# A change to a kernel

A Trainium2 kernel in raw Bass. Each change is traced through the code before it is run; then its result is given, and at the end why.

## The inputs

From the reference program:

~~~python
kernel_name = 'mk_flamingo_gated_d1_seqx_r8_60ec2d'
~~~

The reference program's inputs, by name, type and shape:

~~~text
x: float32 [32, 56, 256]
ctx_2048: float32 [32, 1500, 256]
mask_BxS2_bk0: bool [32, 1500]
g_xattn: float32 [1]
g_ffn: float32 [1]
L0_ffn_W1: float32 [1024, 256]
L0_ffn_W2: float32 [256, 1024]
L0_ffn_W3: float32 [1024, 256]
~~~

## The kernel

This version passes the check below. Lines that stand in the diff are not repeated here, as marked.

~~~python
from contextlib import ExitStack
import concourse.bass as bass
import concourse.mybir as mybir
ALU = mybir.AluOpType
ACT = mybir.ActivationFunctionType
AX = mybir.AxisListType
F32 = mybir.dt.float32
F32R = mybir.dt.float32r
BF16 = mybir.dt.bfloat16
U8 = mybir.dt.uint8
U32 = mybir.dt.uint32
P = 128
B, S, D = 32, 56, 256
M = 1500
# ... lines 15 to 26 stand in the diff
CH = M // NCH
MC = -(-M // P)
MFULL = M // P
MTAIL = M - MFULL * P
MPAD = MC * P
ROUND = 4
ROUNDS = MC // ROUND
SCALE = 1.0 / 16.0
# ... lines 35 to 43 stand in the diff
        def sb(name, shape, dt):
            return ctx.enter_context(nc.sbuf_tensor(name, shape, dt))
        def bank(name):
# ... lines 47 to 55 stand in the diff
        weights_t = sb("weights_t", [P, MC, P], F32)
        q_t = sb("q_t", [P, KD, P], F32)
        norm1 = sb("norm1", [P, D], F32)
        norm2 = sb("norm2", [P, D], F32)
        ht_hi = sb("ht_hi", [P, 2 * KD * GT], F32R)
        ht_lo = sb("ht_lo", [P, 2 * KD * GT], F32R)
        w13_hi = sb("w13_hi", [P, 2, KD, H], F32R)
# ... lines 63 to 72 stand in the diff
        chunk_max = sb("chunk_max", [P, NCH], F32)
        neg_max = sb("neg_max", [P, 1], F32)
        row_sum = sb("row_sum", [P, 1], F32)
        mask_any = sb("mask_any", [P, 1], F32)
        valid = sb("valid", [P, 1], F32)
        inv_sum = sb("inv_sum", [P, 1], F32)
        coef = sb("coef", [P, 1], F32)
        stats = sb("stats", [P, 2, 6], F32)
        mean_var = sb("mean_var", [P, 2, 2], F32)
        var_eps = sb("var_eps", [P, 2], F32)
        minus_half = sb("minus_half", [P, 2], F32)
# ... lines 84 to 99 stand in the diff
        rest_x_loaded = sem("rest_x_loaded")
# ... lines 101 to 107 stand in the diff
        half_set = sem("half_set")
        gates_ready = sem("gates_ready")
        w13_hi_ready = sem("w13_hi_ready")
        w13_lo_ready = sem("w13_lo_ready")
        butterflies = sem("butterflies")
        folded = sem("folded")
        w2_hi_ready = sem("w2_hi_ready")
        w2_lo_ready = sem("w2_lo_ready")
        stats_done = sem("stats_done")
        moments_ready = sem("moments_ready")
        var_eps_ready = sem("var_eps_ready")
        rstd_ready = sem("rstd_ready")
        norm1_ready = sem("norm1_ready")
        norm2_ready = sem("norm2_ready")
        q_turned = sem("q_turned")
        q_ready = sem("q_ready")
        bias_ready = sem("bias_ready")
        scores_ready = sem("scores_ready")
        masked = sem("masked")
        neg_max_ready = sem("neg_max_ready")
        mask_any_ready = sem("mask_any_ready")
        valid_ready = sem("valid_ready")
        inv_sum_ready = sem("inv_sum_ready")
        coef_ready = sem("coef_ready")
        weights_ready = sem("weights_ready")
        weights_turned = sem("weights_turned")
        weights_t_ready = sem("weights_t_ready")
        read_ready = sem("read_ready")
        x2_ready = sem("x2_ready")
        h_turned = sem("h_turned")
        ht_hi_ready = sem("ht_hi_ready")
        ht_lo_ready = sem("ht_lo_ready")
        gate_ready = sem("gate_ready")
        tanh_ready = sem("tanh_ready")
        gated_ready = sem("gated_ready")
        lin_ready = sem("lin_ready")
        hid_ready = sem("hid_ready")
        hid_hi_ready = sem("hid_hi_ready")
        hid_lo_ready = sem("hid_lo_ready")
        down_ready = sem("down_ready")
        out_ready = sem("out_ready")
        stored = sem("stored")
        def turn(j, n):
# ... lines 151 to 164 stand in the diff
                value = spare[engine.engine]
            engine.wait_ge(*once)
            engine.wait_ge(semaphore, value)
        spare = {e.engine: e.alloc_register(name="waited_for") for e in (nc.vector, nc.gpsimd)}
        x_pairs = x.rearrange("(p b s) d -> b s p d", b=2, s=S)
        out_pairs = out.rearrange("(p b s) d -> b s p d", b=2, s=S)
        block = ctx.enter_context(nc.Block())
        @block.sync
        def _(sp):
            sp.dma_start(const_sb[:, :, :], consts).then_inc(consts_loaded, 16)
# ... lines 175 to 225 stand in the diff
            def make_bias(p):
                wait_apart(pool, (half_set, 1), mask_loaded, 16 * p + 16)
# ... lines 228 to 234 stand in the diff
                pool.tensor_tensor(rstd[:, :], var_eps[:, :], minus_half[:, :], ALU.pow)\
# ... lines 236 to 260 stand in the diff
                for j in range(GROUP):
                    step(GROUP * g + j, j, g - 1)
            for j in range(GROUP):
                step(PAIRS - GROUP + j, j, GROUPS - 2, last=j == GROUP - 1)
            for i in range(KH):
                hid_low(GROUPS - 1, i)
        @block.scalar
        def _(act):
            def copy_q(t, bank_):
                act.wait_ge(q_turned, t + 1)
                act.activation(q_t[:, :, :].rearrange("p k t -> p (k t)"), bank_[:, 0:KD * P], ACT.Copy)\
                    .then_inc(q_ready, 1)
            def ht_high(p, j, parity):
                act.wait_ge(h_turned, p + 1)
                act.activation(ht_slice(ht_hi, parity, j), turned_h(turn(j + 1, 0)), ACT.Copy)\
# ... lines 276 to 286 stand in the diff
                    act.dma_start(out_pairs[b, :, bass.ds(GROUP * G, GROUP), :],
                                  tokens[HALF * b:HALF * b + S, bass.ds(GROUP * G, GROUP), :])\
                        .then_inc(stored, 16)
            def copy_weights(p, j, r):
                act.wait_ge(weights_turned, ROUNDS * p + r + 1)
                act.activation(weights_t[:, ROUND * r:ROUND * r + ROUND, :].rearrange("p c t -> p (c t)"),
                               turn(j, 2 + r)[:, :], ACT.Copy).then_inc(weights_t_ready, 1)
            def fold_high():
# ... lines 295 to 315 stand in the diff
                copy_weights(p, j, 0)
                if todo:
# ... lines 318 to 337 stand in the diff
            store(GROUPS - 1)
            act.wait_ge(stored, 32 * GROUPS)
        @block.tensor
        def _(pe):
            def turn_q(t, bank_):
                pe.wait_ge(norm1_ready, t + 1)
                for k in range(KD):
                    mm = pe.transpose(bank_[:, k * P:(k + 1) * P], norm1[:, k * P:(k + 1) * P], ident)
                mm.then_inc(q_turned, 1)
            def turn_h(p, bank_):
                pe.wait_ge(norm2_ready, p + 1)
                for k in range(KD):
                    mm = pe.transpose(bank_[:, k * P:(k + 1) * P], norm2[:, k * P:(k + 1) * P], ident)
                mm.then_inc(h_turned, 1)
            def scores(p, j, first=False):
                pe.wait_ge(q_ready, p + 1)
                for b in range(2):
                    pe.wait_ge(keys_loaded[2 * (j % 2) + b], 8 * p + 16 - 8 * (j % 2))
                for n in range(NCH):
                    if not first:
                        pe.wait_ge(masked, NCH * p - NCH + n + 1)
                    for k in range(KD):
                        for b in range(2):
                            keys = keys_t[:, 2 * (j % 2) + b, k * M + n * CH:k * M + (n + 1) * CH]
                            mm = pe.matmul(score_bank[n][HALF * b:HALF * b + HALF, 0:CH],
# ... lines 363 to 374 stand in the diff
                    for c in range(ROUND):
# ... lines 376 to 386 stand in the diff
                    n = P if c < MFULL else MTAIL
# ... lines 388 to 472 stand in the diff
                                  ALU.subtract, ALU.mult).then_inc(done, 1)
            def tile_of(p):
                return tokens[:, bass.ds(p, 1), :].rearrange("p a d -> p (a d)")
            def mask_and_max(p):
                for n in range(NCH):
                    if n == 0:
                        dve.wait_ge(bias_ready, p + 1)
                    wait_apart(dve, (pads_zero, 2), scores_ready, NCH * p + n + 1)
                    at = slice(n * CH, (n + 1) * CH)
                    dve.tensor_tensor_reduce(weights[:, at], score_bank[n][:, 0:CH], bias[:, at], SCALE, LOWEST,
                                             ALU.add, ALU.max, chunk_max[:, n:n + 1]).then_inc(masked, 1)
                dve.wait_ge(masked, NCH * p + NCH)
                dve.tensor_reduce(neg_max[:, :], chunk_max[:, :], AX.X, ALU.max, negate=True)\
                    .then_inc(neg_max_ready, 1)
            def any_key(p):
                dve.wait_ge(mask_loaded, 16 * p + 16)
                dve.tensor_reduce(mask_any[:, :], mask_bits[:, :], AX.X, ALU.max)\
                    .then_inc(mask_any_ready, 1)
                dve.wait_ge(mask_any_ready, p + 1)
                dve.tensor_scalar(valid[:, :], mask_any[:, :], 1.0, None, ALU.min).then_inc(valid_ready, 1)
            def ht_low(p, j, parity):
                dve.wait_ge(ht_hi_ready, p + 1)
                hi = ht_slice(ht_hi, parity, j).bitcast(F32)
                dve.tensor_tensor(ht_slice(ht_lo, parity, j), turned_h(turn(j + 1, 0)), hi, ALU.subtract)\
# ... lines 497 to 534 stand in the diff
                dve.wait_ge(valid_ready, p + 1)
# ... lines 536 to 587 stand in the diff
                finish(GROUPS - 1, q)
def kernel(x, ctx_2048, mask_BxS2_bk0, g_xattn, g_ffn, L0_ffn_W1, L0_ffn_W2, L0_ffn_W3):
    import numpy as np
    import concourse.bacc as bacc
    from concourse.bass_utils import run_bass_kernel_spmd
    mem = np.ascontiguousarray(ctx_2048)
    w1, w3, w2 = (np.ascontiguousarray(w) for w in (L0_ffn_W1, L0_ffn_W3, L0_ffn_W2))
    def by_width(w):
        return w.T.reshape(KD, P, H).transpose(1, 0, 2)
    h = np.array([[1.0]], np.float32)
    while h.shape[0] < P:
        h = np.block([[h, h], [h, -h]])
    arrays = {
        "x": np.ascontiguousarray(x).reshape(B * S, D),
        "mem_rows": np.ascontiguousarray(mem[:, :MFULL * P].reshape(B, MFULL, P, D).transpose(0, 2, 1, 3))
        .reshape(B, P, MFULL * D),
        "mem_tail": np.ascontiguousarray(mem[:, MFULL * P:]),
        "mem_t": np.ascontiguousarray(mem.reshape(B, M, KD, P).transpose(0, 3, 2, 1)).reshape(B, P, KD * M),
        "mask": np.ascontiguousarray(mask_BxS2_bk0).view(np.uint8).view(np.uint32),
        "g_xattn": np.ascontiguousarray(g_xattn),
        "g_ffn": np.ascontiguousarray(g_ffn),
        "w13": np.ascontiguousarray(np.stack([by_width(w1), by_width(w3)], 1)).reshape(P, 2 * KD * H),
        "w2": np.ascontiguousarray(w2.T.reshape(KH, P, D).transpose(1, 0, 2)).reshape(P, KH * D),
        "consts": np.stack([h, np.eye(P, dtype=np.float32)], 1).astype(np.float32),
    }
    nc = bacc.Bacc("TRN2", target_bir_lowering=False, num_devices=1)
    args = [nc.dram_tensor(name, a.shape, mybir.dt.from_np(a.dtype), kind="ExternalInput").ap()
            for name, a in arrays.items()]
    out = nc.dram_tensor("out", (B * S, D), F32, kind="ExternalOutput").ap()
    gated_block(nc, *args, out)
    r = run_bass_kernel_spmd(nc, [arrays], core_ids=[0])
    return r.results[0]["out"].reshape(B, S, D)
~~~

## The check

Each version is built for the chip and then run in the instruction-level simulator with its race detector on. The run must end, and the outputs must be finite and agree with the reference within bounds. A version can fail by a data race, a semaphore race, a deadlock, NaN or inf, wrong values, a read of memory that it has not written, or a refusal by the build. The simulator fills memory that was never written with NaN and refuses most reads of bytes that still belong to an earlier tile.

## Change 1, to the kernel above

~~~diff
--- before.py
+++ after.py
@@ -15,12 +15,10 @@
 H = 1024
 HALF = 64
 PAIRS = B // 2
-GROUP = 4
+GROUP = 2
 GROUPS = PAIRS // GROUP
-PT = 2 * S
-GT = GROUP * PT
-HP = HALF + S
-HG = GROUP * HP
+GT = GROUP * P
+FIRST = 4
 KD = D // P
 KH = H // P
 NCH = 3
@@ -35,9 +33,8 @@
 NEG = 1e30
 EPS = 1e-5
 LOWEST = -3.0e38
-UP = [[0, 1, 2], [3, 4, 5], [6, 7], []]
-DOWN = [[], [], [], [1, 2, 3]]
-DOWN_LATE = [[], [], [0], []]
+UP = [[0, 1, 2], [4, 5, 6, 7]]
+UP_LATE = [[3], []]
 def gated_block(nc, x, mem_rows, mem_tail, mem_t, mask, g_xattn, g_ffn, w13, w2, consts, out):
     ctx = ExitStack()
     with ctx:
@@ -47,9 +44,9 @@
             return ctx.enter_context(nc.psum_tensor(name, [P, 512], F32))
         def sem(name):
             return ctx.enter_context(nc.semaphore(name))
-        tokens = sb("tokens", [P, PAIRS + 2, D], F32)
+        tokens = sb("tokens", [P, PAIRS, D], F32)
         keys_t = sb("keys_t", [P, 4, KD * M], F32)
-        rows = sb("rows", [P, 2, MC * D], F32)
+        rows = sb("rows", [P, 4, MC * D], F32)
         mask_bits = sb("mask_bits", [P, M // 4], U32)
         bias = sb("bias", [P, M], BF16)
         weights = sb("weights", [P, MPAD], F32)
@@ -63,10 +60,10 @@
         w13_lo = sb("w13_lo", [P, 2, KD, H], F32R)
         w2_hi = sb("w2_hi", [P, KH, D], F32R)
         w2_lo = sb("w2_lo", [P, KH, D], F32R)
-        hid_hi = sb("hid_hi", [P, KH * HG + HALF - S], F32R)
-        hid_lo = sb("hid_lo", [P, KH * HG + HALF - S], F32R)
+        hid_hi = sb("hid_hi", [P, KH, GT], F32R)
+        hid_lo = sb("hid_lo", [P, KH, GT], F32R)
         hid = sb("hid", [P, 2, GT], F32)
-        gated = sb("gated", [P, GT], F32)
+        gated = sb("gated", [P, 2, GT], F32)
         const_sb = sb("const_sb", [P, 2, P], F32)
         gates = sb("gates", [P, 2], F32)
         gates_tanh = sb("gates_tanh", [P, 2], F32)
@@ -84,16 +81,18 @@
         rstd = sb("rstd", [P, 2], F32)
         hadamard = const_sb[:, 0, :]
         ident = const_sb[:, 1, :]
-        stage = rows[:, :, :].rearrange("p a n -> p (a n)")
-        stage13 = stage[:, 0:2 * KD * H]
+        stage = rows[:, 2:4, :].rearrange("p a n -> p (a n)")
+        stage13 = [stage[:, n * KD * H:(n + 1) * KD * H] for n in range(2)]
         stage2 = stage[:, 2 * KD * H:2 * KD * H + KH * D]
-        butterfly_out = stage13[:, 0:KH * D].rearrange("p (a d) -> p a d", a=KH)
+        w2_space = [stage2, stage13[0], stage13[1], stage13[0]]
+        butterfly_out = w2_space[3].rearrange("p (a d) -> p a d", a=KH)
         score_bank = [bank(f"score_bank{n}") for n in range(NCH)]
         read_bank = bank("read_bank")
         turn_bank = [bank("turn_bank0"), bank("turn_bank1")]
-        gate_bank = bank("gate_bank")
-        lin_bank = bank("lin_bank")
-        down_bank = [gate_bank, lin_bank]
+        hidden_bank = bank("hidden_bank")
+        down_bank = bank("down_bank")
+        fold_bank = [hidden_bank, down_bank]
+        up_bank = [(score_bank[0], score_bank[1]), (score_bank[2], hidden_bank)]
         consts_loaded = sem("consts_loaded")
         gates_loaded = sem("gates_loaded")
         first_x_loaded = sem("first_x_loaded")
@@ -101,7 +100,7 @@
         w13_loaded = sem("w13_loaded")
         w2_loaded = sem("w2_loaded")
         keys_loaded = [sem(f"keys_loaded{i}") for i in range(4)]
-        rows_loaded = [sem(f"rows_loaded{i}") for i in range(2)]
+        rows_loaded = [sem(f"rows_loaded{i}") for i in range(4)]
         mask_loaded = sem("mask_loaded")
         pads_zero = sem("pads_zero")
         rest_zero = sem("rest_zero")
@@ -151,14 +150,13 @@
             return turn_bank[(5 * j + n) % 2]
         def ht_slice(tile, parity, j):
             view = tile[:, bass.ds(parity * (KD * GT), KD * GT)].rearrange("p (k t) -> p k t", k=KD)
-            return view[:, :, j * PT:(j + 1) * PT].rearrange("p k (b s) -> p k b s", b=2)
-        def tile_columns(tile, i):
-            at = tile[:, i * HG:i * HG + 1]
-            return bass.AP(at.tensor, at.offset, [at.ap[0], [HP, GROUP], [HALF, 2], [1, S]])
-        def columns(run):
-            return run.rearrange("p (q b s) -> p q b s", q=GROUP, b=2)
+            return view[:, :, j * P:(j + 1) * P]
         def turned_h(bank_):
-            return bank_[:, 0:KD * P].rearrange("p (k b s) -> p k b s", k=KD, b=2)[:, :, :, 0:S]
+            return bank_[:, 0:KD * P].rearrange("p (k t) -> p k t", k=KD)
+        def moments_count(t):
+            if isinstance(t, int) and t >= PAIRS - 1:
+                return PAIRS + t
+            return 2 * t + 2
         def wait_apart(engine, once, semaphore, value):
             if not isinstance(value, int):
                 engine.reg_mov(spare[engine.engine], value)
@@ -175,51 +173,58 @@
             sp.dma_start(gates[:, 0:1], g_xattn.partition_broadcast(P)).then_inc(gates_loaded, 16)
             sp.dma_start(gates[:, 1:2], g_ffn.partition_broadcast(P)).then_inc(gates_loaded, 16)
             sp.wait_ge(pads_zero, 1)
-            for b in range(2):
-                sp.dma_start(tokens[HALF * b:HALF * b + S, 0:GROUP, :], x_pairs[b, :, 0:GROUP, :])\
-                    .then_inc(first_x_loaded, 16)
-            sp.dma_start(stage13, w13).then_inc(w13_loaded, 16)
-            sp.dma_start(stage2, w2).then_inc(w2_loaded, 16)
+            def load_x(first, end, done):
+                for b in range(2):
+                    sp.dma_start(tokens[HALF * b:HALF * b + S, first:end, :], x_pairs[b, :, first:end, :])\
+                        .then_inc(done, 16)
             def load_keys(p, parity):
                 for b in range(2):
                     sp.dma_start(keys_t[:, 2 * parity + b, :], mem_t[2 * p + b])\
                         .then_inc(keys_loaded[2 * parity + b], 16)
-            def load_rows(p):
+            def load_rows(p, parity):
                 for b in range(2):
-                    sp.dma_start(rows[:, b, 0:MFULL * D], mem_rows[2 * p + b])\
-                        .then_inc(rows_loaded[b], 16)
-                    sp.dma_start(rows[0:MTAIL, b, MFULL * D:MC * D], mem_tail[2 * p + b])\
-                        .then_inc(rows_loaded[b], 16)
+                    slot = 2 * parity + b
+                    sp.dma_start(rows[:, slot, 0:MFULL * D], mem_rows[2 * p + b])\
+                        .then_inc(rows_loaded[slot], 16)
+                    sp.dma_start(rows[0:MTAIL, slot, MFULL * D:MC * D], mem_tail[2 * p + b])\
+                        .then_inc(rows_loaded[slot], 16)
             def load_mask(p):
                 bits = mask[bass.ds(2 * p, 2), :]
                 src = bass.AP(bits.tensor, bits.offset, [[M // 4, 2], [0, HALF], [1, M // 4]])
                 sp.dma_start(mask_bits[:, :], src).then_inc(mask_loaded, 16)
-            load_mask(0)
-            load_keys(0, 0)
-            load_keys(1, 1)
-            sp.wait_ge(rest_zero, 1)
-            for b in range(2):
-                sp.dma_start(tokens[HALF * b:HALF * b + S, GROUP:PAIRS, :], x_pairs[b, :, GROUP:PAIRS, :])\
-                    .then_inc(rest_x_loaded, 16)
-            sp.wait_ge(w13_lo_ready, 2)
-            sp.wait_ge(folded, KH // 2)
-            load_rows(0)
-            def after(p, parity):
+            def next_mask(p):
                 sp.wait_ge(bias_ready, p + 1)
                 sp.wait_ge(mask_any_ready, p + 1)
                 load_mask(p + 1)
+            def next_keys(p, parity):
                 sp.wait_ge(scores_ready, NCH * p + NCH)
                 load_keys(p + 2, parity)
+            def next_rows(p, parity):
                 sp.wait_ge(read_ready, p + 1)
-                load_rows(p + 1)
-            with sp.Fori(0, PAIRS // 2 - 1) as i:
-                after(2 * i, 0)
+                load_rows(p + 2, parity)
+            def after(p, parity):
+                next_mask(p)
+                next_keys(p, parity)
+                next_rows(p, parity)
+            load_x(0, FIRST, first_x_loaded)
+            load_mask(0)
+            load_keys(0, 0)
+            sp.dma_start(stage[:, 0:2 * KD * H], w13).then_inc(w13_loaded, 16)
+            sp.dma_start(stage2, w2).then_inc(w2_loaded, 16)
+            load_rows(0, 0)
+            next_mask(0)
+            load_keys(1, 1)
+            sp.wait_ge(folded, KH // 2)
+            load_rows(1, 1)
+            next_keys(0, 0)
+            sp.wait_ge(rest_zero, 1)
+            load_x(FIRST, PAIRS, rest_x_loaded)
+            next_rows(0, 0)
+            with sp.Fori(0, PAIRS // 2 - 2) as i:
                 after(2 * i + 1, 1)
-            sp.wait_ge(bias_ready, PAIRS - 1)
-            sp.wait_ge(mask_any_ready, PAIRS - 1)
-            load_mask(PAIRS - 1)
-            sp.wait_ge(read_ready, PAIRS - 1)
-            load_rows(PAIRS - 1)
+                after(2 * i + 2, 0)
+            after(PAIRS - 3, 1)
+            next_mask(PAIRS - 2)
         @block.gpsimd
         def _(pool):
             pool.memset(minus_half[:, :], -0.5).then_inc(half_set, 1)
@@ -228,7 +233,7 @@
                 pool.tensor_scalar(bias[:, :], mask_bits[:, :].bitcast(U8), -1.0, NEG,
                                    ALU.add, ALU.mult).then_inc(bias_ready, 1)
             def make_rstd(t):
-                wait_apart(pool, (half_set, 1), moments_ready, 2 * t + 2)
+                wait_apart(pool, (half_set, 1), moments_ready, moments_count(t))
                 pool.tensor_scalar(var_eps[:, :], mean_var[:, :, 1], EPS, None, ALU.add)\
                     .then_inc(var_eps_ready, 1)
                 pool.wait_ge(var_eps_ready, t + 1)
@@ -236,25 +241,22 @@
                     .then_inc(rstd_ready, 1)
             def hid_low(G, i):
                 pool.wait_ge(hid_hi_ready, KH * G + i + 1)
-                pool.tensor_tensor(tile_columns(hid_lo, i), columns(hid[:, i % 2, :]),
-                                   tile_columns(hid_hi, i).bitcast(F32), ALU.subtract)\
-                    .then_inc(hid_lo_ready, 1)
+                pool.tensor_tensor(hid_lo[:, i, :], hid[:, i % 2, :], hid_hi[:, i, :].bitcast(F32),
+                                   ALU.subtract).then_inc(hid_lo_ready, 1)
             def step(p, j, G, last=False):
+                if G is not None:
+                    for i in UP[j]:
+                        hid_low(G, i)
                 if not last:
                     pool.wait_ge(masked, NCH * p + NCH)
                     make_bias(p + 1)
                 if G is not None:
-                    for i in UP[j]:
+                    for i in UP_LATE[j]:
                         hid_low(G, i)
                 make_rstd(p + 1)
             make_rstd(0)
             make_bias(0)
-            pool.memset(tokens[:, GROUP:PAIRS + 2, :], 0.0).then_inc(rest_zero, 1)
-            for t in (hid_hi, hid_lo):
-                gaps = t[:, S:KH * HG + HALF - S].bitcast(F32)
-                gaps = bass.AP(gaps.tensor, gaps.offset, [gaps.ap[0], [HP, KH * GROUP], [1, HALF - S]])
-                pool.memset(gaps, 0.0).then_inc(rest_zero, 1)
-                pool.memset(t[:, KH * HG:KH * HG + HALF - S].bitcast(F32), 0.0).then_inc(rest_zero, 1)
+            pool.memset(tokens[:, FIRST:PAIRS, :], 0.0).then_inc(rest_zero, 1)
             for j in range(GROUP):
                 step(j, j, None)
             with pool.Fori(1, GROUPS - 1) as g:
@@ -276,11 +278,11 @@
                     .then_inc(ht_hi_ready, 1)
             def tanh(G, i):
                 act.wait_ge(gate_ready, KH * G + i + 1)
-                act.activation(gated[:, :], gate_bank[:, 0:GT], ACT.Tanh, scale=0.5).then_inc(tanh_ready, 1)
+                act.activation(gated[:, i % 2, :], up_bank[i % 2][0][:, 0:GT], ACT.Tanh, scale=0.5)\
+                    .then_inc(tanh_ready, 1)
             def hid_high(G, i):
                 act.wait_ge(hid_ready, KH * G + i + 1)
-                act.activation(tile_columns(hid_hi, i), columns(hid[:, i % 2, :]), ACT.Copy)\
-                    .then_inc(hid_hi_ready, 1)
+                act.activation(hid_hi[:, i, :], hid[:, i % 2, :], ACT.Copy).then_inc(hid_hi_ready, 1)
             def store(G):
                 act.wait_ge(out_ready, GROUP * G + GROUP)
                 for b in range(2):
@@ -295,21 +297,25 @@
                 for n in range(KH // 2):
                     act.wait_ge(folded, n + 1)
                     act.activation(w2_hi[:, 2 * n:2 * n + 2, :].rearrange("p a d -> p (a d)"),
-                                   down_bank[n % 2][:, :], ACT.Copy, scale=1.0 / 32.0).then_inc(w2_hi_ready, 1)
-            def step(p, j, G, parity, before=None):
+                                   fold_bank[n % 2][:, :], ACT.Copy, scale=1.0 / 32.0).then_inc(w2_hi_ready, 1)
+            def split_w13():
+                for n in range(2):
+                    act.wait_ge(w13_loaded, 16)
+                    act.activation(w13_hi[:, n, :, :].rearrange("p k h -> p (k h)"), stage13[n], ACT.Copy)\
+                        .then_inc(w13_hi_ready, 1)
+            def step(p, j, G, before=None, last=False):
                 if before is not None:
                     ht_high(p - 1, (j - 1) % GROUP, before)
-                copy_q(p + 1, turn(j, 1))
+                if not last:
+                    copy_q(p + 1, turn(j, 1))
                 todo = list(UP[j]) if G is not None else []
-                if todo:
+                if j == 1 and todo:
                     tanh(G, todo[0])
                 act.wait_ge(neg_max_ready, p + 1)
                 act.activation(weights[:, 0:M], weights[:, 0:M], ACT.Exp, bias=neg_max[:, 0:1], scale=1.0,
                                accum_out=row_sum[:, 0:1]).then_inc(weights_ready, 1)
-                if before is None:
-                    fold_high()
                 for n, i in enumerate(todo):
-                    if n:
+                    if n or j == 0:
                         tanh(G, i)
                     if n < len(todo) - 1:
                         hid_high(G, i)
@@ -318,20 +324,29 @@
                     hid_high(G, todo[-1])
                 copy_weights(p, j, 1)
                 copy_weights(p, j, 2)
+                if before is None:
+                    split_w13()
+                    fold_high()
+                if G is not None:
+                    for i in UP_LATE[j]:
+                        tanh(G, i)
+                        hid_high(G, i)
             act.wait_ge(gates_loaded, 32)
             act.activation(gates_tanh[:, :], gates[:, :], ACT.Tanh).then_inc(gates_ready, 1)
             copy_q(0, turn_bank[0])
-            act.wait_ge(w13_loaded, 16)
-            for n in range(2):
-                act.activation(w13_hi[:, n, :, :].rearrange("p k h -> p (k h)"),
-                               stage13[:, n * KD * H:(n + 1) * KD * H], ACT.Copy).then_inc(w13_hi_ready, 1)
             for j in range(GROUP):
-                step(j, j, None, 0, before=0 if j else None)
-            with act.Fori(1, GROUPS) as g:
-                for j in range(GROUP):
-                    step(GROUP * g + j, j, g - 1, g % 2, before=g % 2 if j else (g + 1) % 2)
-                store(g - 1)
+                step(j, j, None, before=0 if j else None)
+            step(GROUP, 0, 0, before=0)
+            step(GROUP + 1, 1, 0, before=1)
+            with act.Fori(2, GROUPS - 1) as g:
+                step(GROUP * g, 0, g - 1, before=(g + 1) % 2)
+                store(g - 2)
+                step(GROUP * g + 1, 1, g - 1, before=g % 2)
+            step(PAIRS - 2, 0, GROUPS - 2, before=GROUPS % 2)
+            store(GROUPS - 3)
+            step(PAIRS - 1, 1, GROUPS - 2, before=(GROUPS - 1) % 2, last=True)
             ht_high(PAIRS - 1, GROUP - 1, (GROUPS - 1) % 2)
+            store(GROUPS - 2)
             for i in range(KH):
                 tanh(GROUPS - 1, i)
                 hid_high(GROUPS - 1, i)
@@ -363,12 +378,12 @@
                                            q_t[:, k, HALF * b:HALF * b + HALF], keys,
                                            start=k == 0, stop=k == KD - 1)
                     mm.then_inc(scores_ready, 1)
-            def turn_weights(p, j, before):
+            def turn_weights(p, j, before, last):
                 pe.wait_ge(weights_ready, p + 1)
                 for r in range(ROUNDS):
                     if r == 0 and before:
                         pe.wait_ge(ht_lo_ready, p)
-                    if r == 1:
+                    if r == 1 and not last:
                         pe.wait_ge(q_ready, p + 2)
                     if r == 2:
                         pe.wait_ge(weights_t_ready, ROUNDS * p + 1)
@@ -376,11 +391,11 @@
                         at = (ROUND * r + c) * P
                         mm = pe.transpose(turn(j, 2 + r)[:, c * P:(c + 1) * P], weights[:, at:at + P], ident)
                     mm.then_inc(weights_turned, 1)
-            def readout(p, first=False):
+            def readout(p, j, first=False):
                 if not first:
                     pe.wait_ge(x2_ready, p)
                 for b in range(2):
-                    pe.wait_ge(rows_loaded[b], 32 * p + 32)
+                    pe.wait_ge(rows_loaded[2 * (j % 2) + b], 16 * p + 32 - 16 * (j % 2))
                 for c in range(MC):
                     if c % ROUND == 0:
                         pe.wait_ge(weights_t_ready, ROUNDS * p + c // ROUND + 1)
@@ -388,85 +403,89 @@
                     for b in range(2):
                         mm = pe.matmul(read_bank[HALF * b:HALF * b + HALF, 0:D],
                                        weights_t[0:n, c, HALF * b:HALF * b + HALF],
-                                       rows[0:n, b, c * D:(c + 1) * D], start=c == 0, stop=c == MC - 1)
+                                       rows[0:n, 2 * (j % 2) + b, c * D:(c + 1) * D], start=c == 0, stop=c == MC - 1)
                 mm.then_inc(read_ready, 1)
-            def up(G, i, parity, first=False):
+            def up(G, i, parity):
                 if i == 0:
                     pe.wait_ge(ht_lo_ready, GROUP * G + GROUP)
                     pe.wait_ge(w13_lo_ready, 2)
-                for m, bank_ in enumerate((gate_bank, lin_bank)):
-                    if i == 0 and first:
-                        pe.wait_ge(w2_lo_ready, KH // 2)
-                    elif i == 0:
-                        pe.wait_ge(out_ready, GROUP * G - 1 + m)
-                    elif m == 0:
-                        pe.wait_ge(gated_ready, KH * G + i)
-                    else:
-                        pe.wait_ge(hid_ready, KH * G + i)
+                if i >= 2:
+                    pe.wait_ge(hid_ready, KH * G + i - 1)
+                for m in range(2):
                     n = 0
                     for k in range(KD):
                         for w, h in ((w13_hi, ht_hi), (w13_hi, ht_lo), (w13_lo, ht_hi)):
                             rhs = h[:, bass.ds(parity * (KD * GT) + k * GT, GT)]
-                            mm = pe.matmul(bank_[:, 0:GT], w[:, m, k, i * P:(i + 1) * P], rhs,
+                            mm = pe.matmul(up_bank[i % 2][m][:, 0:GT],
+                                           w[:, m, k, i * P:(i + 1) * P], rhs,
                                            start=n == 0, stop=n == 3 * KD - 1)
                             n += 1
                     mm.then_inc((gate_ready, lin_ready)[m], 1)
-            def down(G, q):
-                if q == 0:
-                    pe.wait_ge(rest_zero, 5)
-                if q < 2:
-                    pe.wait_ge(hid_lo_ready, KH * G + KH)
-                else:
-                    pe.wait_ge(out_ready, GROUP * G + q - 1)
+            def down(G, q, first=False):
+                pe.wait_ge(hid_lo_ready, KH * G + KH)
+                if not first:
+                    pe.wait_ge(out_ready, GROUP * G + q)
                 n = 0
                 for i in range(KH):
                     for h, w in ((hid_hi, w2_hi), (hid_hi, w2_lo), (hid_lo, w2_hi)):
-                        at = i * HG + q * HP
-                        mm = pe.matmul(down_bank[q % 2][:, 0:D], h[:, at:at + P], w[:, i, :], start=n == 0,
-                                       stop=n == 3 * KH - 1)
+                        mm = pe.matmul(down_bank[:, 0:D], h[:, i, q * P:(q + 1) * P], w[:, i, :],
+                                       start=n == 0, stop=n == 3 * KH - 1)
                         n += 1
                 mm.then_inc(down_ready, 1)
-            def step(p, j, G, parity, before=True, first_ffn=False):
+            def fold():
+                pe.wait_ge(butterflies, 6)
+                for n in range(KH // 2):
+                    if n >= 2:
+                        pe.wait_ge(w2_lo_ready, n - 1)
+                    pe.matmul(fold_bank[n % 2][:, :], hadamard, butterfly_out[:, 2 * n:2 * n + 2, :]
+                              .rearrange("p a d -> p (a d)"), start=True, stop=True).then_inc(folded, 1)
+            def step(p, j, G, parity=None, before=True, first_ffn=False, last=False):
+                if G is not None and (j or not first_ffn):
+                    pe.wait_ge(hid_ready, KH * G + KH // 2 * j)
                 scores(p, j, first=not before)
                 if before:
                     turn_h(p - 1, turn(j, 0))
-                turn_q(p + 1, turn(j, 1))
+                if not last:
+                    turn_q(p + 1, turn(j, 1))
+                if G is not None:
+                    if j == 0 and not first_ffn:
+                        down(G - 1, 1)
+                    pe.wait_ge(masked, NCH * p + NCH)
+                    if first_ffn:
+                        pe.wait_ge(w2_lo_ready, KH // 2)
+                    for i in UP[j]:
+                        up(G, i, parity)
+                turn_weights(p, j, before, last)
+                if G is not None:
+                    for i in UP_LATE[j]:
+                        up(G, i, parity)
+                    if j == 1:
+                        down(G, 0, first_ffn)
+                readout(p, j, first=not before)
                 if not before:
-                    pe.wait_ge(butterflies, 6)
-                    for n in range(KH // 2):
-                        if n >= 2:
-                            pe.wait_ge(w2_lo_ready, n - 1)
-                        pe.matmul(down_bank[n % 2][:, :], hadamard, butterfly_out[:, 2 * n:2 * n + 2, :]
-                                  .rearrange("p a d -> p (a d)"), start=True, stop=True).then_inc(folded, 1)
-                if G is not None:
-                    for i in UP[j]:
-                        up(G, i, parity, first_ffn)
-                    for q in DOWN[j]:
-                        down(G, q)
-                turn_weights(p, j, before)
-                if G is not None:
-                    for q in DOWN_LATE[j]:
-                        down(G, q)
-                readout(p, first=not before)
+                    fold()
             pe.wait_ge(consts_loaded, 16)
             turn_q(0, turn_bank[0])
             for j in range(GROUP):
-                step(j, j, None, None, before=j > 0)
+                step(j, j, None, before=j > 0)
             for j in range(GROUP):
                 step(GROUP + j, j, 0, 0, first_ffn=True)
-            with pe.Fori(2, GROUPS) as g:
+            with pe.Fori(2, GROUPS - 1) as g:
                 for j in range(GROUP):
                     step(GROUP * g + j, j, g - 1, (g + 1) % 2)
+            for j in range(GROUP):
+                step(PAIRS - GROUP + j, j, GROUPS - 2, GROUPS % 2, last=j == GROUP - 1)
             turn_h(PAIRS - 1, turn(GROUP, 0))
+            down(GROUPS - 2, 1)
             for i in range(KH):
                 up(GROUPS - 1, i, (GROUPS - 1) % 2)
             for q in range(GROUP):
                 down(GROUPS - 1, q)
         @block.vector
         def _(dve):
-            def moments(tile, which, t):
+            def moments(tile, which, count):
                 dve.bn_stats(stats[:, which, :], tile).then_inc(stats_done, 1)
-                wait_apart(dve, (pads_zero, 2), stats_done, 2 * t + which + 1)
+                wait_apart(dve, (pads_zero, 2), stats_done, count)
                 dve.bn_aggr(mean_var[:, which, :], stats[:, which, :]).then_inc(moments_ready, 1)
             def normalize(dst, tile, which, done):
                 dve.tensor_scalar(dst[:, :], tile, mean_var[:, which, 0:1], rstd[:, which:which + 1],
@@ -497,38 +516,55 @@
                     .then_inc(ht_lo_ready, 1)
             def hidden(G, i):
                 dve.wait_ge(tanh_ready, KH * G + i + 1)
-                dve.scalar_tensor_tensor(gated[:, :], gated[:, :], 1.0, gate_bank[:, 0:GT], ALU.add, ALU.mult)\
-                    .then_inc(gated_ready, 1)
+                dve.scalar_tensor_tensor(gated[:, i % 2, :], gated[:, i % 2, :], 1.0, up_bank[i % 2][0][:, 0:GT],
+                                         ALU.add, ALU.mult).then_inc(gated_ready, 1)
                 dve.wait_ge(gated_ready, KH * G + i + 1)
                 dve.wait_ge(lin_ready, KH * G + i + 1)
                 if i >= 2:
                     dve.wait_ge(hid_lo_ready, KH * G + i - 1)
-                dve.scalar_tensor_tensor(hid[:, i % 2, :], gated[:, :], 0.5, lin_bank[:, 0:GT],
+                dve.scalar_tensor_tensor(hid[:, i % 2, :], gated[:, i % 2, :], 0.5, up_bank[i % 2][1][:, 0:GT],
                                          ALU.mult, ALU.mult).then_inc(hid_ready, 1)
             def finish(G, q):
                 dve.wait_ge(down_ready, GROUP * G + q + 1)
                 tile = tile_of(GROUP * G + q)
-                dve.scalar_tensor_tensor(tile, down_bank[q % 2][:, 0:D], gates_tanh[:, 1:2], tile,
+                dve.scalar_tensor_tensor(tile, down_bank[:, 0:D], gates_tanh[:, 1:2], tile,
                                          ALU.mult, ALU.add).then_inc(out_ready, 1)
+            def butterfly():
+                dve.wait_ge(w2_loaded, 16)
+                dve.wait_ge(w13_lo_ready, 2)
+                for s in range(3):
+                    if s:
+                        dve.wait_ge(butterflies, 2 * s)
+                    a, b = (w2_space[n].rearrange("p (u two v) -> p u two v", two=2, v=(1 << s) * D)
+                            for n in (s, s + 1))
+                    for o, op in enumerate((ALU.add, ALU.subtract)):
+                        dve.tensor_tensor(b[:, :, o, :], a[:, :, 0, :], a[:, :, 1, :], op).then_inc(butterflies, 1)
             def fold_low():
                 for n in range(KH // 2):
                     dve.wait_ge(w2_hi_ready, n + 1)
                     at = w2_hi[:, 2 * n:2 * n + 2, :].rearrange("p a d -> p (a d)").bitcast(F32)
                     dve.scalar_tensor_tensor(w2_lo[:, 2 * n:2 * n + 2, :].rearrange("p a d -> p (a d)"),
-                                             down_bank[n % 2][:, :], 1.0 / 32.0, at, ALU.mult, ALU.subtract)\
+                                             fold_bank[n % 2][:, :], 1.0 / 32.0, at, ALU.mult, ALU.subtract)\
                         .then_inc(w2_lo_ready, 1)
-            def step(p, j, G, before=None):
+            def split_w13():
+                for n in range(2):
+                    dve.wait_ge(w13_hi_ready, n + 1)
+                    dve.tensor_tensor(w13_lo[:, n, :, :].rearrange("p k h -> p (k h)"), stage13[n],
+                                      w13_hi[:, n, :, :].rearrange("p k h -> p (k h)").bitcast(F32),
+                                      ALU.subtract).then_inc(w13_lo_ready, 1)
+            def step(p, j, G, before=None, first_ffn=False, ahead=True):
                 any_key(p)
                 mask_and_max(p)
                 if before is None:
-                    fold_low()
-                if before is not None:
+                    split_w13()
+                    butterfly()
+                else:
                     ht_low(p - 1, (j - 1) % GROUP, before)
                 if G is not None:
+                    if j == 0 and not first_ffn:
+                        finish(G - 1, 1)
                     for i in UP[j]:
                         hidden(G, i)
-                    for q in DOWN[j]:
-                        finish(G, q)
                 dve.wait_ge(weights_ready, p + 1)
                 dve.reciprocal(inv_sum[:, :], row_sum[:, :]).then_inc(inv_sum_ready, 1)
                 dve.wait_ge(inv_sum_ready, p + 1)
@@ -536,52 +572,47 @@
                 dve.scalar_tensor_tensor(coef[:, :], inv_sum[:, :], valid[:, 0:1], gates_tanh[:, 0:1],
                                          ALU.mult, ALU.mult).then_inc(coef_ready, 1)
                 if G is not None:
-                    for q in DOWN_LATE[j]:
-                        finish(G, q)
+                    for i in UP_LATE[j]:
+                        hidden(G, i)
+                    if j == 1:
+                        finish(G, 0)
                 dve.wait_ge(coef_ready, p + 1)
                 dve.wait_ge(read_ready, p + 1)
                 dve.scalar_tensor_tensor(tile_of(p), read_bank[:, 0:D], coef[:, 0:1], tile_of(p),
                                          ALU.mult, ALU.add).then_inc(x2_ready, 1)
+                if before is None:
+                    fold_low()
                 wait_apart(dve, (pads_zero, 2), x2_ready, p + 1)
-                moments(tile_of(p), 0, p + 1)
-                moments(tile_of(p + 2), 1, p + 1)
+                count = moments_count(p + 1)
+                moments(tile_of(p), 0, count - 1 if ahead else count)
+                if ahead:
+                    moments(tile_of(p + 2), 1, count)
                 dve.wait_ge(rstd_ready, p + 2)
                 normalize(norm2, tile_of(p), 0, norm2_ready)
-                normalize(norm1, tile_of(p + 2), 1, norm1_ready)
-            dve.memset(tokens[:, 0:GROUP, :], 0.0).then_inc(pads_zero, 1)
+                if ahead:
+                    normalize(norm1, tile_of(p + 2), 1, norm1_ready)
+            dve.memset(tokens[:, 0:FIRST, :], 0.0).then_inc(pads_zero, 1)
             dve.memset(weights[:, M:MPAD], 0.0).then_inc(pads_zero, 1)
             dve.wait_ge(first_x_loaded, 32)
-            moments(tile_of(0), 0, 0)
-            moments(tile_of(1), 1, 0)
+            moments(tile_of(0), 0, 1)
+            moments(tile_of(1), 1, 2)
             dve.wait_ge(rstd_ready, 1)
             normalize(norm1, tile_of(0), 0, norm1_ready)
             dve.wait_ge(q_turned, 1)
             normalize(norm1, tile_of(1), 1, norm1_ready)
-            for n in range(2):
-                dve.wait_ge(w13_hi_ready, n + 1)
-                dve.tensor_tensor(w13_lo[:, n, :, :].rearrange("p k h -> p (k h)"),
-                                  stage13[:, n * KD * H:(n + 1) * KD * H],
-                                  w13_hi[:, n, :, :].rearrange("p k h -> p (k h)").bitcast(F32),
-                                  ALU.subtract).then_inc(w13_lo_ready, 1)
-            dve.wait_ge(w2_loaded, 16)
-            dve.wait_ge(w13_lo_ready, 2)
-            spaces = [stage2, stage13[:, 0:KH * D], stage13[:, KH * D:2 * KH * D], stage13[:, 0:KH * D]]
-            for s in range(3):
-                if s:
-                    dve.wait_ge(butterflies, 2 * s)
-                a, b = (spaces[n].rearrange("p (u two v) -> p u two v", two=2, v=(1 << s) * D)
-                        for n in (s, s + 1))
-                for o, op in enumerate((ALU.add, ALU.subtract)):
-                    dve.tensor_tensor(b[:, :, o, :], a[:, :, 0, :], a[:, :, 1, :], op).then_inc(butterflies, 1)
             dve.wait_ge(gates_ready, 1)
             for j in range(GROUP):
-                if j == 2:
-                    dve.wait_ge(rest_x_loaded, 32)
                 step(j, j, None, before=0 if j else None)
-            with dve.Fori(1, GROUPS) as g:
-                for j in range(GROUP):
-                    step(GROUP * g + j, j, g - 1, before=g % 2 if j else (g + 1) % 2)
+            dve.wait_ge(rest_x_loaded, 32)
+            step(GROUP, 0, 0, before=0, first_ffn=True)
+            step(GROUP + 1, 1, 0, before=1)
+            with dve.Fori(2, GROUPS - 1) as g:
+                step(GROUP * g, 0, g - 1, before=(g + 1) % 2)
+                step(GROUP * g + 1, 1, g - 1, before=g % 2)
+            step(PAIRS - 2, 0, GROUPS - 2, before=GROUPS % 2, ahead=False)
+            step(PAIRS - 1, 1, GROUPS - 2, before=(GROUPS - 1) % 2, ahead=False)
             ht_low(PAIRS - 1, GROUP - 1, (GROUPS - 1) % 2)
+            finish(GROUPS - 2, 1)
             for i in range(KH):
                 hidden(GROUPS - 1, i)
             for q in range(GROUP):
~~~

### Trace

**1. Hunks in order.**
- Constants: GROUP 2, GROUPS 8, GT = 256, FIRST = 4, UP/UP_LATE replace UP/DOWN/DOWN_LATE.
- Buffers: tokens 16 tiles, rows 4 slots, hid_hi/hid_lo [P,8,256], gated doubled.
- Staging moves to rows slots 2 and 3; banks become hidden_bank, down_bank, fold_bank, and up_bank over the score banks.
- rows_loaded has four semaphores; ht_slice and turned_h keep pads; moments_count is new.
- SP: load order, rows two pairs ahead.
- Pool: hid_low order, rest_zero down to one increment.
- ACT: split_w13 and fold_high in step 0, store order, peeled steps.
- PE: up, down, fold and readout are reordered, with new waits.
- DVE: butterfly, fold_low, finish and `ahead`.

**2. SBUF bytes per partition.** tokens 16384, keys_t 48000, rows 4·12·256·4 = 49152, mask_bits 1500, bias 3000, weights 6144, weights_t 6144, q_t 1024, norms 2048, ht pair 8192, w13 pair 32768, w2 pair 16384, hid_hi/lo 16384, hid 2048, gated 2048, const 1024. The sum is 212244. The small tensors add 140, giving 212384. With every tensor rounded to 32 B the total is 212736. The Trainium skill's SBUF page gives about 208 KiB usable, here about 212,800 B, so under 100 B remain. Tight, but it fits. PSUM: 3 + 1 + 2 + 1 + 1 = 8 banks.

**3. Staging.** Slots 2 and 3 hold 6144 floats: stage13 takes 4096 and stage2 2048. Does the butterfly overwrite unread w13? `dve.wait_ge(w13_lo_ready, 2)` comes first, and each w13_lo waits for w13_hi, so both readers are done. Passes go stage2→[0]→[1]→[0] with waits 2 and 4. `sp.wait_ge(folded, KH // 2)` precedes load_rows(1, 1), so all four fold matmuls have read the bytes. load_rows(0, 0) uses slots 0 and 1, which staging does not touch.

**4. Step 0 for a cycle.** ACT: copy_q(1), Exp, three copy_weights, split_w13, fold_high. DVE: masks, then waits w13_hi, butterfly, x2, fold_low. PE: scores, turn_q(1), turn_weights (norm1_ready 2 came before the loop), readout, fold. ACT needs only q_turned 2, neg_max_ready 1 and turned weights before split_w13, and PE needs nothing of DVE's butterfly until fold. PE's n = 2 waits w2_lo_ready 1, which DVE reaches after read_ready 1, given before fold. No cycle.

**5. DMA counts.** rows wait `16 * p + 32 - 16 * (j % 2)`: p = 0 gives 32, p = 1 gives 32, p = 2 gives 64, p = 15 gives 256 = 8 loads × 32. Keys: p = 0 and 1 give 16, p = 2 gives 32. The SP loop runs i = 0..5, so after(1)…after(12), then after(13) loads keys and rows 15 and mask 14, and next_mask(14) loads mask 15. Slot reuse waits read_ready p+1 or scores_ready. Full totals are awaited, so mixed partial increments cannot satisfy a wait early.

**6. Tokens.** The first load covers tiles 0–3. Step 0 reads tile 2 and step 1 tile 3; step 2 reads tile 4, after `dve.wait_ge(rest_x_loaded, 32)`. The pad rows of tiles 4–15 come from Pool's memset, awaited by SP through rest_zero before that DMA. Pad columns now flow into ht and hid; their tokens are zero plus a finite readout, so they stay finite and are not stored.

**7. moments_count.** t = 14 gives 30. Step 14 adds one moment: t = 15 gives 16 + 15 = 31. Step 15: 32. Pool's loop ends at p = 13 (t = 14) and its last steps are Python ints, so both engines agree. norm1_ready totals 2 + 14 = 16, what turn_q(15) needs; the last step omits turn_q, copy_q and the q_ready wait together.

**8. Score banks shared with up.** Can scores(p) overwrite an unread up result? The step opens with `pe.wait_ge(hid_ready, KH * G + KH // 2 * j)`: j = 0 needs all of G−1, j = 1 needs i = 0..3, exactly UP[0] plus UP_LATE[0]. up(G, 0) writes score banks after `masked, NCH * p + NCH`. For i ≥ 2, hid_ready 8G+i−1 proves i−2 consumed. The tail up(7, 0) has no such wait itself, but down(6, 1) before it waits hid_lo_ready 56, which follows hid_ready 56. hidden_bank after fold: w2_lo_ready 4.

**9. down_bank.** down(G, q) waits out_ready 2G+q, the number of previous finishes. Only down(0, 0) skips it, behind w2_lo_ready 4. DVE finishes (G, 0) in step j = 1 and (G, 1) in the next j = 0, matching PE order; the last is finish(6, 1), then group 7.

**10. hid and gated reuse.** hid_hi[:, i] for G is written after up(G, i), issued behind down(G−1, 1). The TensorE page says matmuls complete in program order, which closes it. hid slots 0 and 1: finish(G−1, 1) waits down_ready, whose down waited hid_lo_ready 8G. gated slot i: gate_ready follows PE's hid_ready wait for i−2 or the opening wait, or, for i = 0 and 1 in the tail, the hid_lo_ready 56 wait of down(6, 1).

**11. Cycles in a middle trip, p = 4, G = 1.** PE: hid_ready 8, scores, turns, down(0, 1) (hid_lo 8, out_ready 1), up 0–2, turn_weights, up 3, readout. ACT: Exp, tanh/hid_high 0 and 1, tanh 2, copy 0, hid_high 2, copies 1 and 2, tanh 3. DVE hidden(2) waits hid_lo 9, which Pool does before its bias. DVE's late hidden(3) needs only up 3 and tanh 3, and readout does not need it. At j = 1, tanh(4) precedes Exp but up 4 needs only masked; down(1, 0) waits for hid_high(7), after copy 0. All advance.

**12. Parities and turn banks.** Step 2g processes pair 2g−1, parity (g+1)%2; step 2g+1, parity g%2; steps 14 and 15 give 0 and 1. PE reads G = g−1 with (g+1)%2, G = 6 with 0, G = 7 with 1. A half is rewritten in step 2g+1, after the ups of g−2 ended in step 2g−1. turn(2, 0) and turn(0, 0) are both bank 0. Round 0 waits ht_lo_ready p, and readout awaits every copy before the next step.

**13. Stores.** store(g−2) waits out_ready 2g−2, reached in DVE step 2g. Groups 0–4 in the loop, then 5, 6, 7: 8 × 32 = 256, the final wait.

**14. Weighing.** No fault is found. The riskiest access is up writing the score banks, closed by the masked wait and the opening hid_ready wait. The remaining risk is the small SBUF margin. The forecast is a pass.

Verdict before the run: it passes the check (chance of passing: 87 in 100).

### Result

The version passed the check.

## Why change 1 passed

A near version failed with a data race:

~~~text
PsumBankConflict: PSUM bank conflict (core 0): Activation READ(ffn_bank0) and the earlier PE WRITE(ffn_bank0) both use PSUM bank 6, partitions 0-31, and nothing orders them: the earlier instruction is PE instruction #136 and engine Activation is only synchronized with PE instructions through #130.
Prior Instruction I-921 :  PE Matmult out=[dt.float32@ffn_bank0_set+256:[[512, 128], [1, 256]]] in=[dt.float32r@ht_hi_set+256:[[1024, 128], [1, 256]], dt.float32r@w13_lo_set+3072:[[4096, 128], [1, 128]]] start_tensor_calc=False stop_tensor_calc=True tile_size=(128, 128) tile_position=(0, 0)  update:S[lin_ready]++1
[cut]
~~~

From that version to this one (the hunks that bear on the fault; 3 others are left out):

~~~diff
--- before.py
+++ after.py
@@ -90,5 +90,8 @@
         read_bank = bank("read_bank")
         turn_bank = [bank("turn_bank0"), bank("turn_bank1")]
-        ffn_bank = [bank("ffn_bank0"), bank("ffn_bank1")]
+        hidden_bank = bank("hidden_bank")
+        down_bank = bank("down_bank")
+        fold_bank = [hidden_bank, down_bank]
+        up_bank = [(score_bank[0], score_bank[1]), (score_bank[2], hidden_bank)]
         consts_loaded = sem("consts_loaded")
         gates_loaded = sem("gates_loaded")
@@ -276,5 +279,5 @@
             def tanh(G, i):
                 act.wait_ge(gate_ready, KH * G + i + 1)
-                act.activation(gated[:, i % 2, :], ffn_bank[i % 2][:, 0:GT], ACT.Tanh, scale=0.5)\
+                act.activation(gated[:, i % 2, :], up_bank[i % 2][0][:, 0:GT], ACT.Tanh, scale=0.5)\
                     .then_inc(tanh_ready, 1)
             def hid_high(G, i):
@@ -409,8 +412,4 @@
                 if i >= 2:
                     pe.wait_ge(hid_ready, KH * G + i - 1)
-                elif first:
-                    pe.wait_ge(w2_lo_ready, KH // 2)
-                else:
-                    pe.wait_ge(out_ready, GROUP * G - 1 + i)
                 for m in range(2):
                     n = 0
@@ -418,15 +417,17 @@
                         for w, h in ((w13_hi, ht_hi), (w13_hi, ht_lo), (w13_lo, ht_hi)):
                             rhs = h[:, bass.ds(parity * (KD * GT) + k * GT, GT)]
-                            mm = pe.matmul(ffn_bank[i % 2][:, m * GT:(m + 1) * GT],
+                            mm = pe.matmul(up_bank[i % 2][m][:, 0:GT],
                                            w[:, m, k, i * P:(i + 1) * P], rhs,
                                            start=n == 0, stop=n == 3 * KD - 1)
                             n += 1
                     mm.then_inc((gate_ready, lin_ready)[m], 1)
-            def down(G, q):
+            def down(G, q, first=False):
                 pe.wait_ge(hid_lo_ready, KH * G + KH)
+                if not first:
+                    pe.wait_ge(out_ready, GROUP * G + q)
                 n = 0
                 for i in range(KH):
                     for h, w in ((hid_hi, w2_hi), (hid_hi, w2_lo), (hid_lo, w2_hi)):
-                        mm = pe.matmul(ffn_bank[q][:, 0:D], h[:, i, q * P:(q + 1) * P], w[:, i, :],
+                        mm = pe.matmul(down_bank[:, 0:D], h[:, i, q * P:(q + 1) * P], w[:, i, :],
                                        start=n == 0, stop=n == 3 * KH - 1)
                         n += 1
@@ -437,7 +438,9 @@
                     if n >= 2:
                         pe.wait_ge(w2_lo_ready, n - 1)
-                    pe.matmul(ffn_bank[n % 2][:, :], hadamard, butterfly_out[:, 2 * n:2 * n + 2, :]
+                    pe.matmul(fold_bank[n % 2][:, :], hadamard, butterfly_out[:, 2 * n:2 * n + 2, :]
                               .rearrange("p a d -> p (a d)"), start=True, stop=True).then_inc(folded, 1)
             def step(p, j, G, parity=None, before=True, first_ffn=False, last=False):
+                if G is not None and (j or not first_ffn):
+                    pe.wait_ge(hid_ready, KH * G + KH // 2 * j)
                 scores(p, j, first=not before)
                 if before:
@@ -448,12 +451,15 @@
                     if j == 0 and not first_ffn:
                         down(G - 1, 1)
+                    pe.wait_ge(masked, NCH * p + NCH)
+                    if first_ffn:
+                        pe.wait_ge(w2_lo_ready, KH // 2)
                     for i in UP[j]:
-                        up(G, i, parity, first_ffn)
+                        up(G, i, parity)
                 turn_weights(p, j, before, last)
                 if G is not None:
                     for i in UP_LATE[j]:
-                        up(G, i, parity, first_ffn)
+                        up(G, i, parity)
                     if j == 1:
-                        down(G, 0)
+                        down(G, 0, first_ffn)
                 readout(p, j, first=not before)
                 if not before:
@@ -511,5 +517,5 @@
             def hidden(G, i):
                 dve.wait_ge(tanh_ready, KH * G + i + 1)
-                dve.scalar_tensor_tensor(gated[:, i % 2, :], gated[:, i % 2, :], 1.0, ffn_bank[i % 2][:, 0:GT],
+                dve.scalar_tensor_tensor(gated[:, i % 2, :], gated[:, i % 2, :], 1.0, up_bank[i % 2][0][:, 0:GT],
                                          ALU.add, ALU.mult).then_inc(gated_ready, 1)
                 dve.wait_ge(gated_ready, KH * G + i + 1)
@@ -517,10 +523,10 @@
                 if i >= 2:
                     dve.wait_ge(hid_lo_ready, KH * G + i - 1)
-                dve.scalar_tensor_tensor(hid[:, i % 2, :], gated[:, i % 2, :], 0.5, ffn_bank[i % 2][:, GT:2 * GT],
+                dve.scalar_tensor_tensor(hid[:, i % 2, :], gated[:, i % 2, :], 0.5, up_bank[i % 2][1][:, 0:GT],
                                          ALU.mult, ALU.mult).then_inc(hid_ready, 1)
             def finish(G, q):
                 dve.wait_ge(down_ready, GROUP * G + q + 1)
                 tile = tile_of(GROUP * G + q)
-                dve.scalar_tensor_tensor(tile, ffn_bank[q][:, 0:D], gates_tanh[:, 1:2], tile,
+                dve.scalar_tensor_tensor(tile, down_bank[:, 0:D], gates_tanh[:, 1:2], tile,
                                          ALU.mult, ALU.add).then_inc(out_ready, 1)
             def butterfly():
~~~

The weak spot is the Tanh read. It waits only for `gate_ready`, which the sixth gate matmul raises, while PE goes straight on to six lin matmuls.

In the near version both halves shared a bank: `ffn_bank[i % 2][:, m * GT:(m + 1) * GT]`. The message names the m = 1 write at `ffn_bank0_set+256`, raising `lin_ready`. Activation is ordered through PE #130 and the write is #136, six matmuls later. Disjoint columns do not help. The message rejects the pair by bank and partitions, and the Trainium skill's PSUM page says two engines collide on one bank and 32-partition quadrant even at disjoint columns.

This version writes `up_bank[i % 2][m][:, 0:GT]`, and Tanh reads `up_bank[i % 2][0]`, so lin goes to another bank. DVE's first `hidden` instruction, which also reads the gate before waiting on `lin_ready`, is covered the same way.

The extra banks are the score banks. `pe.wait_ge(masked, NCH * p + NCH)` protects the scores, `hid_ready >= KH * G + i - 1` protects the pair used two tiles earlier, and the opening wait on `KH * G + KH // 2 * j` protects up results from the next scores. Each later `down` reuses `down_bank` only after `out_ready`; the first, down(0, 0), follows the folds behind `w2_lo_ready` 4. Removing any of these waits was not run.

On a chip. No chip run of this version is shown, and a pass in the simulator leaves that open.

The trace in hindsight. Steps 8 and 9 carried the forecast: they close score-bank and `down_bank` reuse. No step tests Tanh against the lin matmuls of the same tile, the pair that failed nearby, so the reasons are incomplete.

Step 11 is false twice. "needs only up 3 and tanh 3": with G = 1, `hidden` at i = 3 also waits for `hid_lo_ready` 10. "up 4 needs only masked": it also waits for `hid_ready` 11, behind the step's opening wait for 12. Both are met earlier, so no cycle follows.

The pass settles step 11's deadlock question and the doubt about the small SBUF margin.

To carry over. When the two halves of a matmul result signal separately, check that a reader released by the first does not share a PSUM bank and quadrant with the second's writes. If score banks are borrowed for this, check the waits in both directions.
